# Phase-one endpoint gathers on the GPSIMD queue: full unrolling, indices read in place, and a rolling limit on gathers in flight

A Trainium2 kernel in raw Bass, reviewed for correctness before it was run.

## The reference

~~~python
import numpy as np
import jax
import jax.numpy as jnp
def _softmax(x, axis=-1):
    return jax.nn.softmax(x, axis=axis)
def _gelu(x):
    return jax.nn.gelu(x, approximate=True)
def _silu(x):
    return jax.nn.silu(x)
def _sigmoid(x):
    return jax.nn.sigmoid(x)
def _layernorm(x, axis=-1, eps=1e-05):
    m = jnp.mean(x, axis=axis, keepdims=True)
    v = jnp.var(x, axis=axis, keepdims=True)
    return (x - m) / jnp.sqrt(v + eps)
def _scatter_add(tgt, idx, src, axis=0):
    return tgt.at[idx].add(src)
def _segment_sum(src, seg, n):
    return jax.ops.segment_sum(src, seg, n)
kernel_name = 'mk_gnn_preln_d1_gnn_r32_8821ce'
def setup_inputs(seed: int=0):
    np.random.seed(seed)
    _w = jnp.asarray
    def _rec_inputs():
        import jax
        import jax.numpy as jnp
        _gk = jax.random.key(seed)
        x = -0.000202 + 1 * jax.random.normal(jax.random.fold_in(_gk, 1), (50000, 128), jnp.float32)
        src = jax.random.randint(jax.random.fold_in(_gk, 2), (25000,), 0, 50000, jnp.int32)
        dst = jnp.minimum((50000 * jax.random.uniform(jax.random.fold_in(_gk, 3), (25000,)) ** 2.0).astype(jnp.int32), 49999)
        _o = jnp.argsort(dst, stable=True)
        src = src[_o]
        dst = dst[_o]
        edge_attr_32 = 0.000196303 + 1.00016 * jax.random.normal(jax.random.fold_in(_gk, 11), (25000, 32), jnp.float32)
        return (x, src, dst, edge_attr_32)
    x, src, dst, edge_attr_32 = _rec_inputs()
    def _L0_gnn_setup():
        import jax, jax.numpy as jnp
        import numpy as np
        N = 50000
        E = 25000
        NODE_DIM = 128
        EDGE_DIM = 32
        HIDDEN = 128
        def _linear_params(key, fan_in, fan_out):
            kw, kb = jax.random.split(key)
            bound = 1.0 / np.sqrt(fan_in)
            W = jax.random.uniform(kw, (fan_in, fan_out), minval=-bound, maxval=bound, dtype=jnp.float32)
            b = jax.random.uniform(kb, (fan_out,), minval=-bound, maxval=bound, dtype=jnp.float32)
            return (W, b)
        key = jax.random.key(seed)
        ks = jax.random.split(key, 7)
        h = jax.random.normal(ks[0], (N, NODE_DIM), dtype=jnp.float32)
        edge_index = jax.random.randint(ks[1], (2, E), 0, N, dtype=jnp.int64)
        edge_attr = jax.random.normal(ks[2], (E, EDGE_DIM), dtype=jnp.float32)
        Wm1, bm1 = _linear_params(ks[3], 2 * NODE_DIM + EDGE_DIM, HIDDEN)
        Wm2, bm2 = _linear_params(ks[4], HIDDEN, HIDDEN)
        Wu1, bu1 = _linear_params(ks[5], NODE_DIM + HIDDEN, HIDDEN)
        Wu2, bu2 = _linear_params(ks[6], HIDDEN, NODE_DIM)
        return {'h': h, 'edge_attr': edge_attr, 'Wm1': Wm1, 'bm1': bm1, 'Wm2': Wm2, 'bm2': bm2, 'Wu1': Wu1, 'bu1': bu1, 'Wu2': Wu2, 'bu2': bu2, 'edge_index': edge_index}
    _L0_gnn_all = _L0_gnn_setup()
    _L0_gnn_in = {k: v for k, v in _L0_gnn_all.items() if k in ('Wm1', 'bm1', 'Wm2', 'bm2', 'Wu1', 'bu1', 'Wu2', 'bu2')}
    del _L0_gnn_all
    return {'x': x, 'src': src, 'dst': dst, 'edge_attr_32': edge_attr_32, 'L0_gnn_Wm1': _L0_gnn_in['Wm1'], 'L0_gnn_bm1': _L0_gnn_in['bm1'], 'L0_gnn_Wm2': _L0_gnn_in['Wm2'], 'L0_gnn_bm2': _L0_gnn_in['bm2'], 'L0_gnn_Wu1': _L0_gnn_in['Wu1'], 'L0_gnn_bu1': _L0_gnn_in['bu1'], 'L0_gnn_Wu2': _L0_gnn_in['Wu2'], 'L0_gnn_bu2': _L0_gnn_in['bu2']}
def reference(x, src, dst, edge_attr_32, L0_gnn_Wm1, L0_gnn_bm1, L0_gnn_Wm2, L0_gnn_bm2, L0_gnn_Wu1, L0_gnn_bu1, L0_gnn_Wu2, L0_gnn_bu2):
    import jax
    import jax.numpy as jnp
    def _L0_gnn_ref(h, edge_attr, Wm1, bm1, Wm2, bm2, Wu1, bu1, Wu2, bu2, edge_index):
        import jax, jax.numpy as jnp
        import numpy as np
        N = 50000
        E = 25000
        NODE_DIM = 128
        EDGE_DIM = 32
        HIDDEN = 128
        def _linear_params(key, fan_in, fan_out):
            kw, kb = jax.random.split(key)
            bound = 1.0 / np.sqrt(fan_in)
            W = jax.random.uniform(kw, (fan_in, fan_out), minval=-bound, maxval=bound, dtype=jnp.float32)
            b = jax.random.uniform(kb, (fan_out,), minval=-bound, maxval=bound, dtype=jnp.float32)
            return (W, b)
        src = edge_index[0]
        dst = edge_index[1]
        msg_input = jnp.concatenate([h[src], h[dst], edge_attr], axis=-1)
        x = jax.nn.relu(msg_input @ Wm1 + bm1)
        messages = jax.nn.relu(x @ Wm2 + bm2)
        agg = jax.ops.segment_sum(messages, dst, num_segments=N)
        update_input = jnp.concatenate([h, agg], axis=-1)
        u = jax.nn.relu(update_input @ Wu1 + bu1)
        h_new = h + (u @ Wu2 + bu2)
        return h_new
    edge_index = jnp.stack([src, dst])
    h = jnp.maximum(_layernorm(x, axis=-1), 0.0)
    x = x + _L0_gnn_ref(h, edge_attr_32, L0_gnn_Wm1, L0_gnn_bm1, L0_gnn_Wm2, L0_gnn_bm2, L0_gnn_Wu1, L0_gnn_bu1, L0_gnn_Wu2, L0_gnn_bu2, edge_index)
    return x
_drawn_inputs = setup_inputs
def setup_inputs(seed=0):
    import zlib
    import numpy as np
    out = dict(_drawn_inputs(seed))
    spreads = {}
    factors = {'edge_attr_32': 8.0,
     'L0_gnn_Wm1': 6.792,
     'L0_gnn_bm1': 25.389,
     'L0_gnn_Wm2': 4.96,
     'L0_gnn_bm2': 33.164,
     'L0_gnn_bu1': 6.228,
     'L0_gnn_bu2': 4.107}
    for name, (base, spread) in spreads.items():
        noise = np.random.default_rng([zlib.crc32(name.encode()), seed]).standard_normal(out[name].shape)
        drawn = base * np.exp(spread * noise) if base else spread * noise
        out[name] = jnp.asarray(drawn.astype(out[name].dtype))
    for name, factor in factors.items():
        out[name] = (out[name] * factor).astype(out[name].dtype)
    return out
~~~

## The kernel before

This version passed the check below.

~~~python
from contextlib import ExitStack
import numpy as np
import concourse.bass as bass
from concourse import mybir
F32 = mybir.dt.float32
F32R = mybir.dt.float32r
I32 = mybir.dt.int32
ALU = mybir.AluOpType
ACT = mybir.ActivationFunctionType
AX_X = mybir.AxisListType.X
P = 128
N, E, D, DE = 50000, 25000, 128, 32
W = 4 * P
STEPS = -(-E // W)
ET = 4 * STEPS
SPARE = 3
GROUPS = -(-N // W)
LAST = N - W
NEW = (GROUPS - 1) * W
EPS = 1e-5
STAT = 12
TABLE = 18
assert GROUPS == 2 * STEPS and (NEW - LAST) % 4 == 0
def run_steps(eng, total, first, last, unroll, body):
    first, last = -(-first // unroll) * unroll, last // unroll * unroll
    for s in range(first):
        body(s, s % unroll, s // unroll)
    with eng.Fori(first // unroll, last // unroll) as use:
        for slot in range(unroll):
            body(use * unroll + slot, slot, use)
    for s in range(last, total):
        body(s, s % unroll, s // unroll)
def at_least(s, k):
    return not isinstance(s, int) or s >= k
def below(s, k):
    return not isinstance(s, int) or s < k
def build(nc, x, ends, dst_rows, dst_cols, edge_t, wm1, bm1, wm2, bm2, wu1, bu1, wu2, bu2, out):
    with ExitStack() as ctx:
        def sb(name, shape, dt=F32, on=ctx):
            return on.enter_context(nc.sbuf_tensor(name, shape, dt))
        def ps(name, shape, dt=F32):
            return ctx.enter_context(nc.psum_tensor(name, shape, dt))
        def sem(name):
            return ctx.enter_context(nc.semaphore(name))
        hu_d = nc.dram_tensor("hu_scratch", (GROUPS, P, W), F32).ap()
        xh_d = nc.dram_tensor("xh_scratch", (GROUPS, P, W), F32).ap()
        ext_d = nc.dram_tensor("extremes_scratch", (2, ET), F32).ap()
        rng_d = nc.dram_tensor("ranges_scratch", (GROUPS, 2), I32).ap()
        w_src, w_dst, w_msg = sb("w_src", [P, D]), sb("w_dst", [P, D]), sb("w_msg", [P, D])
        w_edge = sb("w_edge", [DE, D])
        w_uh, w_ua, w_out = sb("w_uh", [P, D]), sb("w_ua", [P, D]), sb("w_out", [P, D])
        b_m1, b_m2, b_u1 = sb("b_m1", [P, 1]), sb("b_m2", [P, 1]), sb("b_u1", [P, 1])
        b_out = sb("b_out", [P, W])
        dst_f = sb("dst_f", [P, ET + SPARE])
        node = sb("node", [P, W])
        minus_base = sb("minus_base", [P, GROUPS])
        ranges = sb("ranges", [1, GROUPS * 2], I32)
        msgs = sb("msgs", [P, ET + SPARE, D])
        hu_i, xh_i = sb("hu_i", [P, 4, W]), sb("xh_i", [P, 4, W])
        ht = sb("ht", [P, 2, 4, W])
        xh_o = sb("xh_o", [P, 2, 2, W])
        banks = [ps(f"bank{i}", [P, W]) for i in range(8)]
        s_w = sem("weights_loaded")
        s_idx = sem("indices_loaded")
        s_cst = sem("constants_made")
        s_pre = sem("table_steps")
        s_ext = sem("extremes_moved")
        s_rng = sem("ranges_moved")
        s_xn = [sem(f"nodes_loaded{i}") for i in range(4)]
        s_xg = [sem(f"ends_gathered{i}") for i in range(4)]
        s_cp = sem("ends_copied")
        s_stat = sem("stat")
        s_sd = sem("sd_ready")
        s_zv = sem("z_by_vector")
        s_za = sem("z_by_scalar")
        s_xs, s_xh = sem("x_and_h_summed"), sem("xh_ready")
        s_tr = sem("transposed")
        s_ht = sem("ht_ready")
        s_hus, s_hu = sem("wh_summed"), sem("wh_ready")
        s_m1, s_m2, s_msg = sem("m1_summed"), sem("m2_summed"), sem("msg_summed")
        s_m1t, s_m2t, s_msgs = sem("m1t_ready"), sem("m2t_ready"), sem("msgs_ready")
        s_sto = [sem(f"scratch_stored{i}") for i in range(2)]
        s_ldh = [sem(f"hu_loaded{i}") for i in range(4)]
        s_ldx = [sem(f"xh_loaded{i}") for i in range(4)]
        s_hot, s_hot_x = sem("first_onehots_ready"), sem("more_onehots_ready")
        s_hot_a, s_hot_v = sem("last_onehots_by_scalar"), sem("last_onehots_by_vector")
        s_rel, s_dist, s_one = sem("places_in_group_ready"), sem("distances_ready"), sem("ones_made")
        s_hi, s_hi_x = sem("high_parts_ready"), sem("more_high_parts_ready")
        s_lo, s_lo_x = sem("low_parts_ready"), sem("more_low_parts_ready")
        s_used = [sem(f"further_tiles_used{i}") for i in range(2)]
        s_agg = sem("u_summed")
        s_pre_u = sem("pre_u_ready")
        s_ut = sem("u_ready")
        s_o = sem("out_summed")
        s_fin = sem("out_ready")
        s_out = [sem(f"out_stored{i}") for i in range(4)]
        def load_hu(sp, g, slot):
            sp.dma_start(hu_i[:, slot, :], hu_d[g]).then_inc(s_ldh[slot], 16)
        def load_xh(sp, g, slot):
            sp.dma_start(xh_i[:, slot, :], xh_d[g]).then_inc(s_ldx[slot], 16)
        with ExitStack() as one:
            ident = sb("ident", [P, P], on=one)
            ends_all = sb("ends_all", [P, STEPS, 8], I32, on=one)
            ends_now = sb("ends_now", [P, 8, 8], I32, on=one)
            dst_i = sb("dst_i", [P, ET + SPARE], I32, on=one)
            minus_i = sb("minus_i", [P, GROUPS], I32, on=one)
            rows_i = sb("rows_i", [ET // 2, 2, P], I32, on=one)
            ext = sb("ext", [ET // 2, 2, 2], on=one)
            base_i = sb("base_i", [GROUPS, 1], I32, on=one)
            first, last = sb("first", [GROUPS, 1], on=one), sb("last", [GROUPS, 1], on=one)
            lo_f, hi_f = sb("lo_f", [GROUPS, 1], on=one), sb("hi_f", [GROUPS, 1], on=one)
            rng_i = sb("rng_i", [GROUPS, 2], I32, on=one)
            xg = sb("xg", [P, 4, 8, D], on=one)
            xn = sb("xn", [P, 4, 8, D], on=one)
            zn = sb("zn", [P, 2, 8, D], on=one)
            edge = sb("edge", [DE, 4, W], on=one)
            bn = sb("bn", [P, 2, 16, 6], on=one)
            pair, diff = sb("pair", [P, 16, 2], on=one), sb("diff", [P, 16], on=one)
            sq, var, sd = (sb(n, [P, 16], on=one) for n in ("sq", "var", "sd"))
            veps, r0, r1, r2 = (sb(n, [P, 16], on=one) for n in ("veps", "r0", "r1", "r2"))
            mean, rstd, shift = (sb(n, [P, 2, 16], on=one) for n in ("mean", "rstd", "shift"))
            m1t, m2t = sb("m1t", [P, W], on=one), sb("m2t", [P, W], on=one)
            spare = zn[:, 0, :, :].rearrange("p t d -> p (t d)")
            ext_all = spare[:, 0:2 * ET].rearrange("p (a k) -> p a k", a=2)
            up_f, down_f = spare[:, 2 * ET:3 * ET], spare[:, 3 * ET:4 * ET]
            spare = zn[:, 1, :, :].rearrange("p t d -> p (t d)")[0:GROUPS]
            reaches, hit = spare[:, 0:ET], spare[:, ET:2 * ET]
            ahead, behind = spare[:, 2 * ET:3 * ET], spare[:, 3 * ET:4 * ET]
            rows_f = xh_o[0:ET // 2, 0, 0, 0:2 * P].rearrange("q (k e) -> q k e", k=2)
            node_i = xh_o[:, 0, 1, :].bitcast(I32)
            up_i, down_i = xh_o[:, 1, 0, 0:ET].bitcast(I32), xh_o[:, 1, 0, ET:2 * ET].bitcast(I32)
            p_tr, (p_m1, p_m2, p_msg, p_hu) = banks[0:4], banks[4:8]
            def load_nodes(eng, s, slot):
                if below(s, STEPS - 1):
                    eng.dma_start(xn[:, slot].rearrange("p (h j) d -> p h (j d)", h=2),
                                  x[bass.ds(s * 2 * W, 2 * W), :].rearrange("(h p j) d -> p h (j d)", h=2, p=P)
                                  ).then_inc(s_xn[slot], 16)
                else:
                    for h, row in enumerate((s * 2 * W, LAST)):
                        eng.dma_start(xn[:, slot, 4 * h:4 * h + 4],
                                      x[row:row + W, :].rearrange("(p j) d -> p j d", p=P)).then_inc(s_xn[slot], 16)
                eng.dma_start(edge[:, slot], edge_t[:, bass.ds(s * W, W)]).then_inc(s_xn[slot], 16)
            def sync_1(sp):
                sp.dma_start(ends_all[:], ends).then_inc(s_idx, 16)
                sp.dma_start(rows_i[:], dst_rows).then_inc(s_ext, 16)
                load_nodes(sp, 0, 0)
                sp.dma_start(dst_i[:], dst_cols).then_inc(s_ext, 16)
                sp.dma_start(b_m1[:], bm1).then_inc(s_w, 16)
                sp.dma_start(b_m2[:], bm2).then_inc(s_w, 16)
                sp.dma_start(b_u1[:], bu1).then_inc(s_w, 16)
                sp.wait_ge(s_pre, 3)
                for a in range(2):
                    sp.dma_start(ext_d[a].rearrange("(q k) -> q k", k=2), ext[:, a, :]).then_inc(s_ext, 16)
                load_nodes(sp, 1, 1)
                sp.wait_ge(s_ext, 64)
                for a in range(2):
                    sp.dma_start(ext_all[:, a, :], ext_d[a].partition_broadcast(P)).then_inc(s_ext, 16)
                for to, of in ((w_src, wm1[0:D]), (w_dst, wm1[D:2 * D]), (w_edge, wm1[2 * D:2 * D + DE]), (w_msg, wm2),
                               (w_ua, wu1[D:2 * D])):
                    sp.dma_start(to[:], of).then_inc(s_w, 16)
                load_nodes(sp, 2, 2)
                load_nodes(sp, 3, 3)
                for to, of in ((w_uh, wu1[0:D]), (w_out, wu2), (b_out, bu2)):
                    sp.dma_start(to[:], of).then_inc(s_w, 16)
                sp.wait_ge(s_pre, TABLE)
                sp.dma_start(rng_d, rng_i[:]).then_inc(s_rng, 16)
                sp.wait_ge(s_rng, 16)
                sp.dma_start(ranges[:], rng_d.rearrange("(o g) c -> o (g c)", o=1)).then_inc(s_rng, 16)
                for half in range(2):
                    sp.wait_ge(s_sto[half], 32 * ((STEPS - 4 + 1 - half) // 2))
                for g in range(4):
                    load_hu(sp, g, g)
                    load_xh(sp, g, g)
                sp.wait_ge(s_rng, 32)
            def gpsimd_1(pool):
                pool.iota(base_i[:], [[0, 1]], base=0, channel_multiplier=W).then_inc(s_cst, 1)
                pool.iota(up_i, [[1, ET]], base=1, channel_multiplier=0).then_inc(s_cst, 1)
                pool.iota(down_i, [[-1, ET]], base=ET, channel_multiplier=0).then_inc(s_cst, 1)
                pool.iota(node_i, [[1, 4], [4, P]], base=0, channel_multiplier=0).then_inc(s_cst, 1)
                pool.iota(minus_i[:], [[-W, GROUPS]], base=0, channel_multiplier=0).then_inc(s_cst, 1)
                pool.memset(ident[:], 0.0).then_inc(s_cst, 1)
                pool.memset(msgs[:, ET:, :], 0.0).then_inc(s_cst, 1)
                pool.wait_ge(s_idx, 16)
                pool.tensor_copy(ends_now[:, 0:4], ends_all[:, 0:4, :]).then_inc(s_cp, 1)
                pool.wait_ge(s_cp, 1)
                def body(s, slot8, use8):
                    slot = slot8 % 4
                    if at_least(s, 4):
                        pool.wait_ge(s_tr, 4 * (s - 3) - 2)
                    if at_least(s, 1):
                        pool.wait_ge(s_xg[(slot8 - 1) % 4], 128 * (2 * use8 + (slot8 - 1) // 4 + 1))
                    if at_least(s, 4):
                        pool.wait_ge(s_cp, 8 * use8 + slot8 - 2)
                    if below(s, STEPS - 4):
                        pool.tensor_copy(ends_now[:, (slot8 + 4) % 8, :], ends_all[:, s + 4, :]
                                         if isinstance(s, int) else ends_all[:, bass.ds(s + 4, 1), :]).then_inc(s_cp, 1)
                    for t in range(8):
                        pool.indirect_dma_start(
                            xg[:, slot, t, :], None, x,
                            bass.IndirectOffsetOnAxis(ap=ends_now[:, slot8, t:t + 1], axis=0)).then_inc(s_xg[slot], 16)
                    if not at_least(s, 1):
                        pool.wait_ge(s_cst, 6)
                        pool.affine_select(out=ident[:], in_=ident[:], compare_op=ALU.not_equal, fill=1.0, base=0,
                                           pattern=[[-1, P]], channel_multiplier=1).then_inc(s_cst, 1)
                run_steps(pool, STEPS, 8, STEPS - 4, 8, body)
            def start_table(dve, did):
                dve.wait_ge(s_ext, 32)
                did(dve.tensor_copy(rows_f, rows_i[:]))
                did(dve.tensor_reduce(ext[:, 0, :], rows_f, AX_X, ALU.min), False)
                did(dve.tensor_reduce(ext[:, 1, :], rows_f, AX_X, ALU.max), False)
                did(dve.tensor_copy(dst_f[:], dst_i[:]), False)
                dve.wait_ge(s_cst, 5)
                did(dve.tensor_copy(node[:], node_i), False)
                did(dve.tensor_copy(minus_base[:], minus_i[:]), False)
                did(dve.tensor_copy(up_f, up_i), False)
                did(dve.tensor_copy(down_f, down_i))
                did(dve.memset(minus_base[:, GROUPS - 1:GROUPS], -float(LAST)), False)
                did(dve.tensor_scalar(first[:], base_i[:], float(LAST), None, ALU.min), False)
                did(dve.tensor_scalar(last[:], base_i[:], float(LAST), float(W - 1), ALU.min, ALU.add))
            def finish_table(dve, did):
                dve.wait_ge(s_ext, 96)
                did(dve.tensor_scalar(reaches, ext_all[0:GROUPS, 1, :], first[:], None, ALU.is_ge))
                did(dve.scalar_tensor_tensor(out=hit, in0=ext_all[0:GROUPS, 0, :], scalar=last[:],
                                             in1=reaches, op0=ALU.is_le, op1=ALU.mult))
                dve.tensor_tensor(ahead, hit, up_f[0:GROUPS], ALU.mult)
                did(dve.tensor_tensor(behind, hit, down_f[0:GROUPS], ALU.mult))
                dve.tensor_reduce(hi_f[:], ahead, AX_X, ALU.max)
                did(dve.tensor_reduce(lo_f[:], behind, AX_X, ALU.max))
                did(dve.tensor_scalar(r0[0:GROUPS, 0:1], lo_f[:], 2.0, None, ALU.max))
                dve.tensor_scalar(rng_i[:, 0:1], r0[0:GROUPS, 0:1], -1.0, float(ET), ALU.mult, ALU.add)
                did(dve.tensor_scalar(r1[0:GROUPS, 0:1], r0[0:GROUPS, 0:1], -1.0, float(ET + 2), ALU.mult, ALU.add))
                did(dve.tensor_tensor(rng_i[:, 1:2], r1[0:GROUPS, 0:1], hi_f[:], ALU.max))
            VECTOR_TILES = 9
            assert 8 < VECTOR_TILES < 12
            def vector_1(dve):
                steps = [0]
                def did(ins, wait=True):
                    steps[0] += 1
                    ins.then_inc(s_pre, 1)
                    if wait:
                        dve.wait_ge(s_pre, steps[0])
                start_table(dve, did)
                def stat_of_nodes(s, slot, t):
                    dve.bn_stats(bn[:, slot % 2, 8 + t, :], xn[:, slot, t, :])
                def stat_of_ends(s, slot, use):
                    dve.wait_ge(s_xg[slot], 128 * use + 128)
                    for t in range(8):
                        ins = dve.bn_stats(bn[:, slot % 2, t, :], xg[:, slot, t, :])
                    ins.then_inc(s_stat, 1)
                def statistics(s, slot, between):
                    half = slot % 2
                    if at_least(s, 2):
                        dve.wait_ge(s_za, 2 * (s - 1))
                        dve.wait_ge(s_zv, 3 * (s - 1))
                    dve.wait_ge(s_stat, STAT * s + 1)
                    dve.tensor_tensor(pair[:], bn[:, half, :, 1:3], bn[:, half, :, 4:6], ALU.add).then_inc(s_stat, 1)
                    dve.tensor_tensor(diff[:], bn[:, half, :, 1], bn[:, half, :, 4], ALU.subtract).then_inc(s_stat, 1)
                    between(0)
                    dve.wait_ge(s_stat, STAT * s + 3)
                    dve.scalar_tensor_tensor(out=sq[:], in0=diff[:], scalar=0.25, in1=diff[:], op0=ALU.mult,
                                             op1=ALU.mult).then_inc(s_stat, 1)
                    dve.tensor_scalar(mean[:, half], pair[:, :, 0], 0.5, None, ALU.mult).then_inc(s_stat, 1)
                    between(1)
                    dve.wait_ge(s_stat, STAT * s + 5)
                    dve.scalar_tensor_tensor(out=var[:], in0=pair[:, :, 1], scalar=1.0 / D, in1=sq[:], op0=ALU.mult,
                                             op1=ALU.add).then_inc(s_stat, 1)
                    between(2)
                    dve.wait_ge(s_stat, STAT * s + 6)
                    dve.tensor_scalar(veps[:], var[:], EPS, None, ALU.add).then_inc(s_stat, 1)
                    for i in range(3, 6):
                        between(i)
                    dve.wait_ge(s_sd, s + 1)
                    dve.reciprocal(r0[:], sd[:]).then_inc(s_stat, 1)
                    between(6)
                    dve.wait_ge(s_stat, STAT * s + 8)
                    dve.scalar_tensor_tensor(out=r1[:], in0=r0[:], scalar=-0.5, in1=r0[:], op0=ALU.mult,
                                             op1=ALU.mult).then_inc(s_stat, 1)
                    between(7)
                    dve.wait_ge(s_stat, STAT * s + 9)
                    dve.tensor_tensor(r2[:], r1[:], veps[:], ALU.mult).then_inc(s_stat, 1)
                    between(8)
                    dve.wait_ge(s_stat, STAT * s + 10)
                    dve.scalar_tensor_tensor(out=rstd[:, half], in0=r2[:], scalar=1.5, in1=r0[:], op0=ALU.add,
                                             op1=ALU.mult).then_inc(s_stat, 1)
                    between(9)
                    dve.wait_ge(s_stat, STAT * s + 11)
                    dve.scalar_tensor_tensor(out=shift[:, half], in0=mean[:, half], scalar=-1.0, in1=rstd[:, half], op0=ALU.mult,
                                             op1=ALU.mult).then_inc(s_stat, 1)
                    between(10)
                    between(11)
                def x_plus_h(s, slot, h):
                    half = slot % 2
                    dve.scalar_tensor_tensor(
                        out=xh_o[:, half, h, :].rearrange("p (j d) -> p j d", j=4), in0=zn[:, half, 4 * h:4 * h + 4, :],
                        scalar=0.0, in1=xn[:, slot, 4 * h:4 * h + 4, :], op0=ALU.max, op1=ALU.add).then_inc(s_xs, 1)
                def add_b_out(s, slot, h):
                    dve.wait_ge(s_xs, 2 * s + h + 1)
                    dve.tensor_tensor(xh_o[:, slot % 2, h, :], xh_o[:, slot % 2, h, :], b_out[:], ALU.add
                                      ).then_inc(s_xh, 1)
                def normalise(s, slot):
                    if at_least(s, 2):
                        dve.wait_ge(s_tr, 4 * (s - 1))
                        dve.wait_ge(s_xs, 2 * (s - 1))
                    for t in range(VECTOR_TILES):
                        if t < 8:
                            of = to = xg[:, slot, t, :]
                        else:
                            of, to = xn[:, slot, t - 8, :], zn[:, slot % 2, t - 8, :]
                        ins = dve.tensor_scalar(to, of, mean[:, slot % 2, t:t + 1], rstd[:, slot % 2, t:t + 1],
                                                ALU.subtract, ALU.mult)
                        if t in (3, 7, VECTOR_TILES - 1):
                            ins.then_inc(s_zv, 1)
                def body(s, slot, use):
                    prev, prev2 = (slot - 1) % 4, (slot - 2) % 4
                    if below(s, STEPS):
                        dve.wait_ge(s_xn[slot], 32 * use + 32 + (0 if below(s, STEPS - 1) else 16))
                    def between(i):
                        if i < 8 and below(s, STEPS):
                            stat_of_nodes(s, slot, i)
                        if i == 8 and at_least(s, 2):
                            dve.wait_ge(s_za, 2 * (s - 1))
                            dve.wait_ge(s_zv, 3 * (s - 1))
                            if at_least(s, 4):
                                dve.wait_ge(s_sto[slot % 2], 64 * use + (32 if slot >= 2 else 0) - 32)
                        if i in (8, 9) and at_least(s, 2):
                            x_plus_h(s - 2, prev2, i - 8)
                        if i >= 10 and at_least(s, 2):
                            if not at_least(s, 3):
                                dve.wait_ge(s_w, 16 * 11)
                            add_b_out(s - 2, prev2, i - 10)
                    if at_least(s, 1) and below(s, STEPS + 1):
                        statistics(s - 1, prev, between)
                        normalise(s - 1, prev)
                    else:
                        for i in range(12):
                            between(i)
                    if not at_least(s, 1):
                        finish_table(dve, did)
                        assert steps[0] == TABLE
                    if below(s, STEPS):
                        stat_of_ends(s, slot, use)
                run_steps(dve, STEPS + 2, 4, STEPS - 1, 4, body)
            def scalar_1(act):
                act.wait_ge(s_w, 16 * 11)
                def body(s, slot, use):
                    has_norm = at_least(s, 1) and below(s, STEPS + 1)
                    has_msg = at_least(s, 2)
                    prev = (slot - 1) % 4
                    def normalise(tiles):
                        for t in tiles:
                            ins = act.activation(zn[:, prev % 2, t - 8, :], xn[:, prev, t - 8, :], ACT.Identity,
                                                 bias=shift[:, prev % 2, t:t + 1], scale=rstd[:, prev % 2, t:t + 1])
                        ins.then_inc(s_za, 1)
                    def relu(qs):
                        for q in qs:
                            act.wait_ge(s_tr, 4 * (s - 1) + q + 1)
                            act.activation(ht[:, prev % 2, q, :], p_tr[q][:], ACT.Relu).then_inc(s_ht, 1)
                    def w_h(s, half, n):
                        act.wait_ge(s_hus, 2 * s + n + 1)
                        act.activation(ht[:, half, 2 + n, :], p_hu[:], ACT.Identity, bias=b_u1[:]).then_inc(s_hu, 1)
                    def store(s, half):
                        to = bass.ds(2 * s, 2)
                        act.wait_ge(s_ht, 4 * (s + 1))
                        act.wait_ge(s_hu, 2 * (s + 1))
                        act.dma_start(hu_d[to].rearrange("g p f -> p g f"), ht[:, half, 2:4]).then_inc(s_sto[half], 16)
                        act.wait_ge(s_xh, 2 * (s + 1))
                        act.dma_start(xh_d[to].rearrange("g p f -> p g f"), xh_o[:, half]).then_inc(s_sto[half], 16)
                    if has_norm:
                        act.wait_ge(s_stat, STAT * (s - 1) + 7)
                        act.activation(sd[:], veps[:], ACT.Sqrt).then_inc(s_sd, 1)
                    if at_least(s, 3):
                        w_h(s - 3, (slot - 3) % 2, 1)
                    if has_msg:
                        act.wait_ge(s_m1, s - 1)
                        act.activation(m1t[:], p_m1[:], ACT.Relu, bias=b_m1[:]).then_inc(s_m1t, 1)
                        w_h(s - 2, slot % 2, 0)
                    if has_norm:
                        act.wait_ge(s_stat, STAT * (s - 1) + 12)
                        normalise(range(VECTOR_TILES, 12))
                    if at_least(s, 3):
                        store(s - 3, (slot + 1) % 2)
                    if has_msg:
                        act.wait_ge(s_m2, s - 1)
                        act.activation(m2t[:], p_m2[:], ACT.Relu, bias=b_m2[:]).then_inc(s_m2t, 1)
                    if has_norm:
                        normalise(range(12, 16))
                    if has_norm:
                        relu(range(2))
                    if below(s, STEPS - 1) and at_least(s, 3):
                        act.wait_ge(s_xh, 2 * (s - 2))
                        act.wait_ge(s_m1, s - 2)
                        load_nodes(act, s + 1, (slot + 1) % 4)
                    if has_msg:
                        act.wait_ge(s_msg, s - 1)
                        act.activation(msgs[:, bass.ds(4 * (s - 2), 4), :], p_msg[:].rearrange("p (j d) -> p j d", j=4),
                                       ACT.Copy).then_inc(s_msgs, 1)
                    if has_norm:
                        if at_least(s, 3):
                            act.wait_ge(s_sto[prev % 2], 64 * use + (-32, 0, 0, 32)[slot])
                        relu(range(2, 4))
                    if not below(s, STEPS + 1):
                        w_h(s - 2, slot % 2, 1)
                        store(s - 2, slot % 2)
                run_steps(act, STEPS + 2, 4, STEPS - 2, 4, body)
            def tensor_1(pe):
                pe.wait_ge(s_w, 16 * 11)
                pe.wait_ge(s_cst, 8)
                def transposes(s, slot, qs):
                    for q in qs:
                        pe.wait_ge(s_zv, 3 * s + min(q, 2) + 1)
                        if q >= 2:
                            pe.wait_ge(s_za, 2 * s + q - 1)
                        if at_least(s, 1):
                            pe.wait_ge(s_ht, 4 * (s - 1) + q + 1)
                        for j in range(4):
                            of = xg[:, slot, 4 * q + j, :] if q < 2 else zn[:, slot % 2, 4 * (q - 2) + j, :]
                            ins = pe.transpose(p_tr[q][:, j * P:(j + 1) * P], of, ident[:])
                        ins.then_inc(s_tr, 1)
                def w_h(s, slot, n):
                    pe.wait_ge(s_ht, 4 * s + 3 + n)
                    if n or at_least(s, 1):
                        pe.wait_ge(s_hu, 2 * s + n)
                    pe.matmul(p_hu[:], w_uh[:], ht[:, slot % 2, 2 + n, :], start=True, stop=True).then_inc(s_hus, 1)
                def messages(s, slot, use, part):
                    if part == 0:
                        pe.wait_ge(s_ht, 4 * s + 2)
                        pe.wait_ge(s_xn[slot], 32 * use + 32 + (0 if below(s, STEPS - 1) else 16))
                        if at_least(s, 1):
                            pe.wait_ge(s_m1t, s)
                        pe.matmul(p_m1[:], w_src[:], ht[:, slot % 2, 0, :], start=True, stop=False)
                        pe.matmul(p_m1[:], w_dst[:], ht[:, slot % 2, 1, :], start=False, stop=False)
                        pe.matmul(p_m1[:], w_edge[:], edge[:, slot, :], start=False, stop=True).then_inc(s_m1, 1)
                        w_h(s, slot, 0)
                    if part == 1:
                        pe.wait_ge(s_m1t, s + 1)
                        pe.matmul(p_m2[:], w_msg[:], m1t[:], start=True, stop=True).then_inc(s_m2, 1)
                        w_h(s, slot, 1)
                    if part == 2:
                        pe.wait_ge(s_m2t, s + 1)
                        if at_least(s, 1):
                            pe.wait_ge(s_msgs, s)
                        for j in range(4):
                            ins = pe.matmul(p_msg[:, j * D:(j + 1) * D], m2t[:, j * P:(j + 1) * P], w_ua[:],
                                            start=True, stop=True)
                        ins.then_inc(s_msg, 1)
                def body(s, slot, use):
                    prev, prev2 = (slot - 1) % 4, (slot - 2) % 4
                    for part, qs in enumerate(((), (0, 1), (2, 3))):
                        if at_least(s, 2):
                            messages(s - 2, prev2, use - (slot < 2), part)
                        if at_least(s, 1) and below(s, STEPS + 1):
                            transposes(s - 1, prev, qs)
                run_steps(pe, STEPS + 2, 4, STEPS - 1, 4, body)
            with nc.Block() as block:
                block.sync(sync_1)
                block.gpsimd(gpsimd_1)
                block.vector(vector_1)
                block.scalar(scalar_1)
                block.tensor(tensor_1)
        with ExitStack() as two:
            hot = sb("hot", [P, 16, W], F32R, on=two)
            high, low = sb("high", [P, 16, D], F32R, on=two), sb("low", [P, 16, D], F32R, on=two)
            u_t = sb("u_t", [P, 2, W], on=two)
            place, ones = sb("place", [P, 4], on=two), sb("ones", [P, 1], on=two)
            dist = sb("dist", [P, W], on=two)
            out_o = xh_o[:].rearrange("p a b w -> p (a b) w")
            p_agg, p_out = banks[0:4], banks[4:8]
            def sync_2(sp):
                for half in range(2):
                    sp.wait_ge(s_sto[half], 32 * ((STEPS + 1 - half) // 2))
                def store(g, slot):
                    sp.wait_ge(s_fin, g + 1)
                    if below(g, GROUPS - 1):
                        rows, of = out[bass.ds(g * W, W), :], out_o[:, slot, :]
                    else:
                        rows, of = out[NEW:N, :], out_o[(NEW - LAST) // 4:P, slot, :]
                    sp.dma_start(rows.rearrange("(p j) d -> p (j d)", j=4), of).then_inc(s_out[slot], 16)
                def body(g, slot, use):
                    if at_least(g, 3) and below(g, GROUPS - 1):
                        sp.wait_ge(s_ut, g - 2)
                        load_hu(sp, g + 1, (slot + 1) % 4)
                    if below(g, GROUPS) and at_least(g, 4):
                        sp.wait_ge(s_fin, g - 3)
                        load_xh(sp, g, slot)
                    if at_least(g, 4):
                        store(g - 4, slot)
                run_steps(sp, GROUPS + 4, 4, GROUPS, 4, body)
                for slot in range(4):
                    sp.wait_ge(s_out[slot], 16 * len(range(slot, GROUPS, 4)))
            class EdgeTiles:
                def __init__(self, eng, name):
                    self.eng = eng
                    self.regs = [eng.alloc_register(f"{name}_range{i}") for i in range(8)]
                    self.count = eng.alloc_register(f"{name}_count")
                    eng.reg_mov(self.count, 0)
                    self.in_pair = [eng.alloc_register(f"{name}_in_pair{i}") for i in range(2)]
                    for count in self.in_pair:
                        eng.reg_mov(count, 1)
                def up_to(self):
                    self.eng.reg_add(self.count, self.count, 1)
                    return self.eng.snap(self.count, min_val=1, max_val=GROUPS * ET)
                def wait_for_slot(self, pair):
                    count = self.in_pair[pair]
                    self.eng.wait_ge(s_used[pair], self.eng.snap(count, min_val=1, max_val=GROUPS * ET))
                    self.eng.reg_add(count, count, 1)
                def visit(self, g, slot, regular, more, before=None):
                    eng = self.eng
                    if slot == 0:
                        n = 8 if below(g, GROUPS - 3) else 2 * (GROUPS - g)
                        eng.load(self.regs[0:n], ranges[0:1, bass.ds(g * 2, n)])
                    lo = eng.snap(self.regs[2 * slot], min_val=0, max_val=ET - 2)
                    hi = eng.snap(self.regs[2 * slot + 1], min_val=2, max_val=ET)
                    if before is not None:
                        before(lo + 1)
                    regular(lo, 2 * slot, 0)
                    with eng.If(hi > lo + 2):
                        more(lo + 2, 8 + slot, None)
                        with eng.If(hi > lo + 3):
                            with eng.Fori(lo + 3, hi, 4) as k:
                                more(k, 12, 0)
                                more(k + 1, 13, 0)
                                with eng.If(hi > k + 2):
                                    more(k + 2, 14, 1)
                                    more(k + 3, 15, 1)
                    regular(lo + 1, 2 * slot + 1, 1)
            def gpsimd_2(pool):
                tiles = EdgeTiles(pool, "pool")
                def body(g, slot, use):
                    def part(k, at):
                        return pool.tensor_tensor(low[:, at, :], msgs[:, k, :], high[:, at, :].bitcast(F32), ALU.subtract)
                    def regular(k, at, n):
                        pool.wait_ge(s_hi, 2 * g + n + 1)
                        part(k, at).then_inc(s_lo, 1)
                    def more(k, at, pair):
                        pool.wait_ge(s_hi_x, tiles.up_to())
                        part(k, at).then_inc(s_lo_x, 1)
                    def place_of(k):
                        if slot < 3:
                            if at_least(g, 4):
                                pool.wait_ge(s_dist, 3 * use + slot - 2)
                            pool.tensor_tensor(place[:, slot:slot + 1], dst_f[:, bass.ds(k, 1)],
                                               minus_base[:, bass.ds(g, 1)], ALU.add).then_inc(s_rel, 1)
                    if not at_least(g, 1):
                        pool.memset(ones[:], 1.0).then_inc(s_one, 1)
                    tiles.visit(g, slot, regular, more, place_of)
                run_steps(pool, GROUPS, 4, GROUPS, 4, body)
            def vector_2(dve):
                tiles = EdgeTiles(dve, "dve")
                def onehots(g, slot):
                    def onehot(k, at):
                        return dve.tensor_scalar(hot[:, at, :], node[:], dst_f[:, bass.ds(k, 1)],
                                                 minus_base[:, bass.ds(g, 1)], ALU.subtract, ALU.is_equal)
                    def regular(k, at, n):
                        if n == 0:
                            onehot(k, at).then_inc(s_hot, 1)
                        elif slot == 3:
                            onehot(k, at).then_inc(s_hot_v, 1)
                    def more(k, at, pair):
                        if pair is not None:
                            tiles.wait_for_slot(pair)
                        tiles.up_to()
                        onehot(k, at).then_inc(s_hot_x, 1)
                    if at_least(g, 4):
                        dve.wait_ge(s_agg, g - 3)
                    tiles.visit(g, slot, regular, more)
                def add_w_h(g, slot, use):
                    dve.wait_ge(s_agg, g + 1)
                    dve.wait_ge(s_ldh[slot], 16 * use + 16)
                    dve.tensor_tensor(hu_i[:, slot, :], p_agg[slot][:], hu_i[:, slot, :], ALU.add).then_inc(s_pre_u, 1)
                def finish(g, slot, use):
                    dve.wait_ge(s_o, g + 1)
                    dve.wait_ge(s_ldx[slot], 16 * use + 16)
                    if at_least(g, 4):
                        dve.wait_ge(s_out[slot], 16 * use)
                    elif not at_least(g, 1):
                        for half in range(2):
                            dve.wait_ge(s_sto[half], 32 * ((STEPS + 1 - half) // 2))
                    dve.tensor_tensor(out_o[:, slot, :], p_out[slot][:], xh_i[:, slot, :], ALU.add).then_inc(s_fin, 1)
                def body(g, slot, use):
                    if below(g, GROUPS):
                        onehots(g, slot)
                    if at_least(g, 2) and below(g, GROUPS + 2):
                        add_w_h(g - 2, (slot - 2) % 4, use - (slot < 2))
                    if at_least(g, 4):
                        finish(g - 4, slot, use - 1)
                run_steps(dve, GROUPS + 4, 8, GROUPS, 4, body)
            def scalar_2(act):
                tiles = EdgeTiles(act, "act")
                def high_parts(g, slot, use):
                    def part(k, at):
                        return act.activation(high[:, at, :], msgs[:, k, :], ACT.Copy)
                    def regular(k, at, n):
                        count = 3 * use + slot + 1
                        if n == 1 and slot < 3:
                            act.wait_ge(s_rel, count)
                            if at_least(g, 1):
                                act.wait_ge(s_hot_a, count - 1)
                            act.activation(dist[:], node[:], ACT.Abs, bias=place[:, slot:slot + 1], scale=-1.0
                                           ).then_inc(s_dist, 1)
                        part(k, at).then_inc(s_hi, 1)
                        if n == 1 and slot < 3:
                            act.wait_ge(s_dist, count)
                            if not at_least(g, 1):
                                act.wait_ge(s_one, 1)
                            act.activation(hot[:, at, :], dist[:], ACT.Relu, bias=ones[:], scale=-1.0
                                           ).then_inc(s_hot_a, 1)
                    def more(k, at, pair):
                        if pair is not None:
                            tiles.wait_for_slot(pair)
                        tiles.up_to()
                        part(k, at).then_inc(s_hi_x, 1)
                    if at_least(g, 4):
                        act.wait_ge(s_agg, g - 3)
                    tiles.visit(g, slot, regular, more)
                def u_of(g, slot):
                    act.wait_ge(s_pre_u, g + 1)
                    if at_least(g, 2):
                        act.wait_ge(s_o, g - 1)
                    act.activation(u_t[:, slot % 2, :], hu_i[:, slot, :], ACT.Relu).then_inc(s_ut, 1)
                def body(g, slot, use):
                    if below(g, GROUPS):
                        high_parts(g, slot, use)
                    if at_least(g, 2):
                        u_of(g - 2, (slot - 2) % 4)
                run_steps(act, GROUPS + 2, 4, GROUPS, 4, body)
            def tensor_2(pe):
                tiles = EdgeTiles(pe, "pe")
                for pair in range(2):
                    pe.matmul(p_out[0][:, 0:D], w_out[:], w_out[:], start=True, stop=True).then_inc(s_used[pair], 2)
                def sums(g, slot, use):
                    to = p_agg[slot][:]
                    def add(at, stop, start=False):
                        pe.matmul(to, low[:, at, :], hot[:, at, :], start=start, stop=False, skip_group_check=True)
                        return pe.matmul(to, high[:, at, :], hot[:, at, :], start=False, stop=stop,
                                         skip_group_check=True)
                    def regular(k, at, n):
                        if n == 0:
                            pe.wait_ge(s_hot, g + 1)
                        elif slot < 3:
                            pe.wait_ge(s_hot_a, 3 * use + slot + 1)
                        else:
                            pe.wait_ge(s_hot_v, use + 1)
                        pe.wait_ge(s_lo, 2 * g + n + 1)
                        ins = add(at, n == 1, n == 0)
                        if n == 1:
                            ins.then_inc(s_agg, 1)
                    def more(k, at, pair):
                        count = tiles.up_to()
                        pe.wait_ge(s_hot_x, count)
                        pe.wait_ge(s_lo_x, count)
                        ins = add(at, False)
                        if pair is not None:
                            ins.then_inc(s_used[pair], 1)
                    if at_least(g, 4):
                        pe.wait_ge(s_pre_u, g - 3)
                    tiles.visit(g, slot, regular, more)
                def outs(g, slot):
                    to = p_out[slot]
                    if at_least(g, 4):
                        pe.wait_ge(s_fin, g - 3)
                    pe.wait_ge(s_ut, g + 1)
                    for j in range(4):
                        ins = pe.matmul(to[:, j * D:(j + 1) * D], u_t[:, slot % 2, j * P:(j + 1) * P],
                                        w_out[:], start=True, stop=True)
                    ins.then_inc(s_o, 1)
                def body(g, slot, use):
                    if at_least(g, 3):
                        outs(g - 3, (slot - 3) % 4)
                    if below(g, GROUPS):
                        sums(g, slot, use)
                run_steps(pe, GROUPS + 3, 8, GROUPS, 4, body)
            with nc.Block() as block:
                block.sync(sync_2)
                block.gpsimd(gpsimd_2)
                block.vector(vector_2)
                block.scalar(scalar_2)
                block.tensor(tensor_2)
def kernel(**inputs):
    import concourse.bacc as bacc
    from concourse.bass_utils import run_bass_kernel_spmd
    src, dst = np.asarray(inputs["src"]), np.asarray(inputs["dst"])
    pad = ET * P - E
    both = np.stack([np.pad(a, (0, pad)).reshape(STEPS, 4, P) for a in (src, dst)], 1)
    ends = both.reshape(STEPS, 8, P).transpose(2, 0, 1)
    dst_rows = np.pad(dst, (0, pad), mode="edge").reshape(ET // 2, 2, P)
    dst_cols = np.pad(dst, (0, pad + SPARE * P), constant_values=-1).reshape(ET + SPARE, P).T
    edge_t = np.pad(np.asarray(inputs["edge_attr_32"]), ((0, pad), (0, 0))).T
    def get(name):
        return np.asarray(inputs["L0_gnn_" + name])
    arrays = {
        "x": np.asarray(inputs["x"]), "ends": ends, "dst_rows": dst_rows, "dst_cols": dst_cols, "edge_t": edge_t,
        "wm1": get("Wm1"), "bm1": get("bm1").reshape(D, 1), "wm2": get("Wm2"), "bm2": get("bm2").reshape(D, 1),
        "wu1": get("Wu1"), "bu1": get("bu1").reshape(D, 1), "wu2": get("Wu2"),
        "bu2": np.broadcast_to(get("bu2"), (P, 4, D)).reshape(P, W),
    }
    arrays = {k + "_in": np.ascontiguousarray(v) for k, v in arrays.items()}
    nc = bacc.Bacc("TRN2", target_bir_lowering=False, num_devices=1)
    args = [nc.dram_tensor(k, v.shape, mybir.dt.from_np(v.dtype), kind="ExternalInput").ap() for k, v in arrays.items()]
    out = nc.dram_tensor("out", (N, D), F32, kind="ExternalOutput").ap()
    build(nc, *args, out)
    return run_bass_kernel_spmd(nc, [arrays], core_ids=[0]).results[0]["out"]
~~~

## The change

The gather loop is unrolled over all 49 steps, so each indirect DMA takes its index column straight from `ends_all`. The `ends_now` staging ring, its copies and the `s_cp` semaphore go away. The rule that a whole step of eight gathers must land before the next step is issued is replaced by a rolling window: before each gather, the queue waits for the one `IN_FLIGHT` places earlier. Four gathers then stay outstanding and the queue does not drain at step boundaries.

~~~diff
--- before.py
+++ after.py
@@ -19,8 +19,9 @@
 NEW = (GROUPS - 1) * W
 EPS = 1e-5
 STAT = 12
 TABLE = 18
+IN_FLIGHT = 4
 assert GROUPS == 2 * STEPS and (NEW - LAST) % 4 == 0
 def run_steps(eng, total, first, last, unroll, body):
     first, last = -(-first // unroll) * unroll, last // unroll * unroll
     for s in range(first):
@@ -67,9 +68,8 @@
         s_ext = sem("extremes_moved")
         s_rng = sem("ranges_moved")
         s_xn = [sem(f"nodes_loaded{i}") for i in range(4)]
         s_xg = [sem(f"ends_gathered{i}") for i in range(4)]
-        s_cp = sem("ends_copied")
         s_stat = sem("stat")
         s_sd = sem("sd_ready")
         s_zv = sem("z_by_vector")
         s_za = sem("z_by_scalar")
@@ -100,9 +100,8 @@
             sp.dma_start(xh_i[:, slot, :], xh_d[g]).then_inc(s_ldx[slot], 16)
         with ExitStack() as one:
             ident = sb("ident", [P, P], on=one)
             ends_all = sb("ends_all", [P, STEPS, 8], I32, on=one)
-            ends_now = sb("ends_now", [P, 8, 8], I32, on=one)
             dst_i = sb("dst_i", [P, ET + SPARE], I32, on=one)
             minus_i = sb("minus_i", [P, GROUPS], I32, on=one)
             rows_i = sb("rows_i", [ET // 2, 2, P], I32, on=one)
             ext = sb("ext", [ET // 2, 2, 2], on=one)
@@ -180,30 +179,24 @@
                 pool.iota(minus_i[:], [[-W, GROUPS]], base=0, channel_multiplier=0).then_inc(s_cst, 1)
                 pool.memset(ident[:], 0.0).then_inc(s_cst, 1)
                 pool.memset(msgs[:, ET:, :], 0.0).then_inc(s_cst, 1)
                 pool.wait_ge(s_idx, 16)
-                pool.tensor_copy(ends_now[:, 0:4], ends_all[:, 0:4, :]).then_inc(s_cp, 1)
-                pool.wait_ge(s_cp, 1)
-                def body(s, slot8, use8):
-                    slot = slot8 % 4
-                    if at_least(s, 4):
-                        pool.wait_ge(s_tr, 4 * (s - 3) - 2)
-                    if at_least(s, 1):
-                        pool.wait_ge(s_xg[(slot8 - 1) % 4], 128 * (2 * use8 + (slot8 - 1) // 4 + 1))
-                    if at_least(s, 4):
-                        pool.wait_ge(s_cp, 8 * use8 + slot8 - 2)
-                    if below(s, STEPS - 4):
-                        pool.tensor_copy(ends_now[:, (slot8 + 4) % 8, :], ends_all[:, s + 4, :]
-                                         if isinstance(s, int) else ends_all[:, bass.ds(s + 4, 1), :]).then_inc(s_cp, 1)
+                for s in range(STEPS):
+                    slot, use = s % 4, s // 4
+                    if s >= 4:
+                        pool.wait_ge(s_tr, 4 * (s - 4) + 2)
                     for t in range(8):
+                        n = 8 * s + t - IN_FLIGHT
+                        if n >= 0:
+                            of, at = divmod(n, 8)
+                            pool.wait_ge(s_xg[of % 4], 128 * (of // 4) + 16 * (at + 1))
                         pool.indirect_dma_start(
                             xg[:, slot, t, :], None, x,
-                            bass.IndirectOffsetOnAxis(ap=ends_now[:, slot8, t:t + 1], axis=0)).then_inc(s_xg[slot], 16)
-                    if not at_least(s, 1):
+                            bass.IndirectOffsetOnAxis(ap=ends_all[:, s, t:t + 1], axis=0)).then_inc(s_xg[slot], 16)
+                    if s == 0:
                         pool.wait_ge(s_cst, 6)
                         pool.affine_select(out=ident[:], in_=ident[:], compare_op=ALU.not_equal, fill=1.0, base=0,
                                            pattern=[[-1, P]], channel_multiplier=1).then_inc(s_cst, 1)
-                run_steps(pool, STEPS, 8, STEPS - 4, 8, body)
             def start_table(dve, did):
                 dve.wait_ge(s_ext, 32)
                 did(dve.tensor_copy(rows_f, rows_i[:]))
                 did(dve.tensor_reduce(ext[:, 0, :], rows_f, AX_X, ALU.min), False)
~~~

## The check

The check is the build for the chip, then a run in the instruction-level simulator with its race detector on. The run must end, and the outputs must be finite and agree with the reference within bounds. The ways it can end:

A. it passes
B. a data race: two accesses to the same memory (SBUF, PSUM or DRAM) that nothing orders, a PSUM bank conflict among them
C. a semaphore race: a wait that different increments can meet, or an increment or clear that is not ordered with a wait and can change what the wait sees
D. deadlock or hang: instructions wait on each other for ever, whether the build finds the cycle, the simulator stops, or the run times out
E. NaN or inf turns up in an output or on the way
F. wrong values: finite, but they differ from the reference by more than the check allows
G. a read of memory that was never written or still holds another tile's data, or an access out of bounds
H. the build refuses the kernel: no space, an operand or instruction that the hardware rules do not allow, or a check of the builder such as low-precision accumulation
I. the chip stops the program with an error

## The review, before the run

Only `gpsimd_1` changes. STEPS is 49 and GROUPS is 98, so the loop issues 392 gathers.

**Index source.** `ends_all` is written by one sync DMA, and Pool waits with `pool.wait_ge(s_idx, 16)` before the first gather. Nothing writes it later. `ends_all[:, s, t:t+1]` is a static [128, 1] int32 slice, the same shape as the old `ends_now` slice. Padding indices are 0, so they are in bounds. `s_cp` and `ends_now` have no remaining users. Safe.

**Reuse of `xg`.** Step s overwrites the slot of step s-4. The new wait `4 * (s - 4) + 2` equals the old `4 * (s - 3) - 2`. It is met after transposes q=0 and q=1 of step s-4, which are the last readers of `xg`. PE waited on `s_zv` for those, so the DVE reads and in-place writes are ordered too. Safe.

**Consumer of the gathers.** `dve.wait_ge(s_xg[slot], 128 * use + 128)` needs all eight increments of 16. The next increments on that semaphore come four steps later, behind `s_tr`. This wait has only one way to be met. Safe.

**Deadlock.** The gather waited for is always four issues back. Step 4 needs `s_tr >= 2`, which depends on the gathers of step 0, all issued by then. `affine_select` still follows the first eight gathers and brings `s_cst` to 8 for PE. No cycle.

**The rolling wait.** This place deserves the least trust:
`pool.wait_ge(s_xg[of % 4], 128 * (of // 4) + 16 * (at + 1))`.
All eight gathers of a step increment the same semaphore, `s_xg[slot]`.

- At s=0, t=4, n=0: the wait is `s_xg[0] >= 16`. Gathers 0, 1, 2 and 3 are all outstanding, each adding 16 to `s_xg[0]`. Any one of them, or a mix of partial counts, meets the wait.
- At s=0, t=7, n=3: the wait is `>= 64`, with gathers 0 to 6 issued for a possible 112. Which ones supplied the 64 is not fixed.
- At s=1, t=0: the wait is `s_xg[0] >= 80`, with all eight issued for 128. Still ambiguous.
- At s=1, t=3: the wait is `>= 128`, the full sum. Only this one of the eight has a single meaning.

So seven waits of eight per step take a partial count while later DMAs add to the same semaphore. Nothing orders those later increments with the wait. The Trainium skill's DMA page warns of exactly this: DMAs do not complete in order even on one queue, and two in flight on one semaphore can satisfy a wait meant for the first. It asks for one semaphore per in-flight slot.

The old code waited only for 128 per use, the total of everything issued. Other DMA waits of the kernel follow the same discipline: `s_w` at 176, `s_ext` at 32, 64 and 96, `s_xn` at whole loads, and `s_ldh` and `s_out` per slot.

In mitigation, the wait only throttles. No instruction reads a gathered row on its strength, so values should be right and no data race follows. The fault lies in the semaphore itself, and a detector that requires each wait to have a definite set of increments will report it at the first such wait. The change escapes only if the detector treats completions on the GPSIMD queue as ordered.

**Other points.** The unrolled stream is a few hundred Pool instructions. SBUF use shrinks by 256 bytes per partition. Arithmetic and layouts are unchanged. Fewer gathers are in flight than before, four against eight.

Chances: A 0.21, B 0.03, C 0.71, D 0.02, E 0.00, F 0.01, G 0.01, H 0.01, I 0.00.
Forecast: C

## The result

The version failed with a semaphore race.

~~~text
SemaphoreRace: Pool (I-119) waits for semaphore $110 ends_gathered0 >= 16, which can be met by Pool (I-107) (incremented it to 16) and also by Pool (I-116) (incremented it to 64): on hardware the wait may pass after either.
~~~

## The repair

A later version passed the same check. Against the failing version:

~~~diff
--- before.py
+++ after.py
@@ -20,7 +20,6 @@
 EPS = 1e-5
 STAT = 12
 TABLE = 18
-IN_FLIGHT = 4
 assert GROUPS == 2 * STEPS and (NEW - LAST) % 4 == 0
 def run_steps(eng, total, first, last, unroll, body):
     first, last = -(-first // unroll) * unroll, last // unroll * unroll
@@ -68,7 +67,7 @@
         s_ext = sem("extremes_moved")
         s_rng = sem("ranges_moved")
         s_xn = [sem(f"nodes_loaded{i}") for i in range(4)]
-        s_xg = [sem(f"ends_gathered{i}") for i in range(4)]
+        s_xg = [[sem(f"ends_gathered{i}_{half}") for half in range(2)] for i in range(4)]
         s_stat = sem("stat")
         s_sd = sem("sd_ready")
         s_zv = sem("z_by_vector")
@@ -185,13 +184,12 @@
                     if s >= 4:
                         pool.wait_ge(s_tr, 4 * (s - 4) + 2)
                     for t in range(8):
-                        n = 8 * s + t - IN_FLIGHT
-                        if n >= 0:
-                            of, at = divmod(n, 8)
-                            pool.wait_ge(s_xg[of % 4], 128 * (of // 4) + 16 * (at + 1))
+                        if t % 4 == 0 and s >= 1:
+                            of, half = s - 1, t // 4
+                            pool.wait_ge(s_xg[of % 4][half], 64 * (of // 4 + 1))
                         pool.indirect_dma_start(
                             xg[:, slot, t, :], None, x,
-                            bass.IndirectOffsetOnAxis(ap=ends_all[:, s, t:t + 1], axis=0)).then_inc(s_xg[slot], 16)
+                            bass.IndirectOffsetOnAxis(ap=ends_all[:, s, t:t + 1], axis=0)).then_inc(s_xg[slot][t // 4], 16)
                     if s == 0:
                         pool.wait_ge(s_cst, 6)
                         pool.affine_select(out=ident[:], in_=ident[:], compare_op=ALU.not_equal, fill=1.0, base=0,
@@ -236,8 +234,9 @@
                 def stat_of_nodes(s, slot, t):
                     dve.bn_stats(bn[:, slot % 2, 8 + t, :], xn[:, slot, t, :])
                 def stat_of_ends(s, slot, use):
-                    dve.wait_ge(s_xg[slot], 128 * use + 128)
                     for t in range(8):
+                        if t % 4 == 0:
+                            dve.wait_ge(s_xg[slot][t // 4], 64 * use + 64)
                         ins = dve.bn_stats(bn[:, slot % 2, t, :], xg[:, slot, t, :])
                     ins.then_inc(s_stat, 1)
                 def statistics(s, slot, between):
~~~

## Which parts matter

Each of these was run through the same check:

- the repair without its part at lines 23 to 23 (from `IN_FLIGHT = 4`) of the failing version: passed the check

## Why

**The fault.** Two lines of `gpsimd_1` cause it together. Every gather of a step ends in `.then_inc(s_xg[slot], 16)`, so eight gathers count on one semaphore. The throttle then waits for part of that count: `pool.wait_ge(s_xg[of % 4], 128 * (of // 4) + 16 * (at + 1))`.

**How the message comes about.** The wait value is 16 on `ends_gathered0` only when `of` is 0 and `at` is 0. That is n = 0, reached at s = 0, t = 4. So I-119 belongs to the fifth gather.

By then the gathers t = 0, 1, 2 and 3 have been issued, each adding 16 to `s_xg[0]`. In issue order they bring it to 16, 32, 48 and 64. I-107 ("incremented it to 16") is therefore the first gather and I-116 ("incremented it to 64") the fourth.

No line orders the four completions. If the fourth gather lands first, it alone supplies the 16. The wait is written for gather 0, but the semaphore cannot tell it from gather 3.

The Trainium skill's page "DMA: Bandwidth & Descriptors" goes further. A DMA's 16 is made of single increments from up to 16 engines, so the 16 can also be a mixture of parts.

The pattern goes beyond the first wait. The eight waits that refer to step 0 ask for 16, 32, 48, 64, 80, 96, 112 and 128. At the first four, 64, 80, 96 and 112 have been issued; at the last four, 128. Only the wait for 128 takes everything issued. The tool names the first; the others come from the arithmetic.

**What the repair does.** Two changes remove the fault and belong together:

- `s_xg` becomes two semaphores per slot, and a gather increments `s_xg[slot][t // 4]`.
- Pool waits only at t = 0 and t = 4, for `s_xg[of % 4][half]` to reach `64 * (of // 4 + 1)` with `of = s - 1`.

Four gathers of 16 give each semaphore 64 per use of its slot. When Pool waits on a half of step s - 1, all four gathers of that half have been issued. The next increments on the same semaphore belong to step s + 3, further down Pool's own code. The awaited value is the whole sum issued so far, so only the completion of all four can meet it. This is a cure, not a silenced check.

The `stat_of_ends` part follows from the split. `s_xg[slot]` is now a pair, so DVE waits for `64 * use + 64` on each half before that half's four `bn_stats`. The old DVE wait for `128 * use + 128` was itself a full total and not part of the fault.

Removing `IN_FLIGHT = 4` has nothing to do with it. The repair with that line left in passed, since nothing reads the constant any more.

The repair also changes the throttle. Pool may now have the whole of one half-step outstanding while it issues the next, so up to eight gathers are in flight where four were intended.

**Not settled.** No run shows the later partial waits being reported one by one. Returning to one full wait of 128 per step, on the old semaphores, should also give each wait a single meaning. One semaphore per gather in flight would keep a rolling window of four; not run. No timing is shown for either version.

## On a chip

On a chip the wait can pass before the gather it was written for has landed, because the skill's DMA page says completions are not in order and shared counts fill early. By the code, that only loosens the throttle: DVE still waits for the full 128 before it reads `xg`, and slot reuse waits on `s_tr`, so no wrong value follows from it. Whether the extra gathers in flight would do other harm is not shown.

## The review in hindsight

The review forecast C and named the very wait in the message: "At s=0, t=4, n=0: the wait is `s_xg[0] >= 16`. Gathers 0, 1, 2 and 3 are all outstanding". The deciding step was to set each awaited value beside the sum already issued on that semaphore, and to find only 128 unambiguous. It also kept apart the ambiguous wait and the data, which DVE's full wait protects.

One closing line is wrong: "Fewer gathers are in flight than before, four against eight." That takes the intended window as a fact, although the review had just shown that the wait does not identify a gather. At s = 1, t = 0 the wait is for 80 with eight gathers issued. Ten increments from each of the eight would meet it, and the ninth gather would then be issued with all eight unfinished. The line does not affect the forecast.

## What to carry to other kernels

When a change turns a wait for a whole batch of DMAs into a rolling window, set each awaited value beside the sum of all increments that may already be issued on that semaphore. If the value is smaller and nothing holds the later increments back until the earlier ones have landed, different completions can meet it, and the same queue does not order them. Hold the later increments back until the earlier ones have landed, or give each group that is waited for on its own a semaphore of its own and wait for its full total, as the repair does with two halves, and check that no later increment on it is issued before that wait has passed or the increments it counts have landed. An ambiguous wait can fail the check even when it only throttles, as here.
